# A change to a kernel

A Trainium2 kernel in Tile. Each change is traced through the code before it is run; then its result is given, and at the end why.

## The inputs

The reference program's inputs, by name, type and shape:

~~~text
x: float32 [8, 512, 32, 32]
L0_conv_norm_w: float32 [512]
L0_conv_norm_b: float32 [512]
L0_conv_qkv_w: float32 [1536, 512]
L0_conv_qkv_b: float32 [1536]
L0_conv_proj_w: float32 [512, 512]
L0_conv_proj_b: float32 [512]
L1_conv_gn_gamma: float32 [512]
L1_conv_gn_beta: float32 [512]
L1_conv_wq: float32 [512, 512]
L1_conv_bq: float32 [512]
L1_conv_wk: float32 [512, 512]
L1_conv_bk: float32 [512]
L1_conv_wv: float32 [512, 512]
L1_conv_bv: float32 [512]
L1_conv_wo: float32 [512, 512]
L1_conv_bo: float32 [512]
~~~

## The kernel

This version passes the check below.

~~~python
from contextlib import ExitStack
import concourse.bass as bass
import concourse.tile as tile
from concourse import mybir
from concourse._compat import with_exitstack
from concourse.masks import make_identity
FP = mybir.dt.float32
AF = mybir.ActivationFunctionType
ALU = mybir.AluOpType
AX = mybir.AxisListType
PSUM = bass.MemoryType.PSUM
P = 128
C = 512
NC = C // P
N = 1024
NT = N // P
HALF = 512
HD = 64
GS = 16
GQ0 = 256
GQ1 = 512
EPS = 1e-5
V_NW0, V_NB0, V_BQ0, V_BK0, V_BV0, V_BP0 = (NC * i for i in range(6))
V_NW1, V_NB1, V_BQ1, V_BK1, V_BV1, V_BO1 = (NC * i for i in range(6, 12))
@with_exitstack
def two_attention_blocks(
    ctx: ExitStack,
    tc: tile.TileContext,
    x: bass.AP,
    w_qkv0: bass.AP,
    w_proj0: bass.AP,
    w_q1: bass.AP,
    w_k1: bass.AP,
    w_v1: bass.AP,
    w_o1: bass.AP,
    vectors: bass.AP,
    out: bass.AP,
):
    nc = tc.nc
    B = x.shape[0]
    const = ctx.enter_context(tc.tile_pool(name="const", bufs=1))
    xpool = ctx.enter_context(tc.tile_pool(name="x", bufs=2 * NC))
    hpool = ctx.enter_context(tc.tile_pool(name="h", bufs=NC))
    qkpool = ctx.enter_context(tc.tile_pool(name="qk", bufs=NC))
    vpool = ctx.enter_context(tc.tile_pool(name="v", bufs=NT))
    ppool = ctx.enter_context(tc.tile_pool(name="p", bufs=3))
    ptpool = ctx.enter_context(tc.tile_pool(name="pt", bufs=2))
    small = ctx.enter_context(tc.tile_pool(name="small", bufs=4))
    ps_s = ctx.enter_context(tc.tile_pool(name="ps_s", bufs=2, space=PSUM))
    ps_1 = ctx.enter_context(tc.tile_pool(name="ps_1", bufs=4, space=PSUM))
    def load_x(b):
        src = x[b].rearrange("(cc p) h w -> cc p (h w)", p=P)
        xs = []
        for cc in range(NC):
            t = xpool.tile([P, N], FP, tag="x", name=f"x_{b}_{cc}")
            nc.sync.dma_start(t, src[cc])
            xs.append(t)
        return xs
    xs_next = load_x(0)
    vec = const.tile([P, 12 * NC], FP, tag="vec", name="vec")
    nc.sync.dma_start(vec, vectors)
    def load_w(src, name, queue):
        t = const.tile([P, NC, src.shape[1]], FP, tag=name, name=name)
        queue.dma_start(t, src.rearrange("(cc p) o -> p cc o", p=P))
        return t
    wv0 = load_w(w_qkv0[:, 2 * C : 3 * C], "wv0", nc.scalar)
    wq0 = load_w(w_qkv0[:, 0:C], "wq0", nc.sync)
    wk0 = load_w(w_qkv0[:, C : 2 * C], "wk0", nc.scalar)
    wp0 = load_w(w_proj0, "wp0", nc.sync)
    wv1 = load_w(w_v1, "wv1", nc.sync)
    wq1 = load_w(w_q1, "wq1", nc.sync)
    wk1 = load_w(w_k1, "wk1", nc.sync)
    wo1 = load_w(w_o1, "wo1", nc.sync)
    ident = const.tile([P, P], FP, tag="ident", name="ident")
    make_identity(nc, ident)
    in_group = const.tile([P, P // GS, GS], FP, tag="in_group", name="in_group")
    nc.gpsimd.memset(in_group, 1.0 / GS)
    nc.gpsimd.affine_select(
        out=in_group, in_=in_group, pattern=[[-GS, P // GS], [0, GS]],
        compare_op=ALU.is_ge, fill=0.0, base=0, channel_multiplier=1,
    )
    nc.gpsimd.affine_select(
        out=in_group, in_=in_group, pattern=[[GS, P // GS], [0, GS]],
        compare_op=ALU.is_ge, fill=0.0, base=GS - 1, channel_multiplier=-1,
    )
    in_sample = const.tile([P, P], FP, tag="in_sample", name="in_sample")
    nc.gpsimd.memset(in_sample, 1.0 / C)
    minus_half = const.tile([P, NC], FP, tag="minus_half", name="minus_half")
    nc.gpsimd.memset(minus_half, -0.5)
    turn = [0]
    def evacuate(dst, src):
        turn[0] += 1
        if turn[0] % 2:
            nc.vector.tensor_copy(dst, src)
        else:
            nc.scalar.copy(dst, src)
    def evacuate_plus(dst, src, bias):
        turn[0] += 1
        if turn[0] % 2:
            nc.vector.tensor_scalar(dst, src, bias, None, ALU.add)
        else:
            nc.scalar.activation(dst, src, AF.Identity, bias=bias)
    def average(stat, layer, name):
        ps = ps_1.tile([P, HALF], FP, tag="ps1", name=f"ps_{name}")
        mean = small.tile([P, NC], FP, tag="mean", name=f"mean_{name}")
        if layer == 0:
            nc.tensor.matmul(
                ps[:, :NC], in_group.rearrange("p g s -> p (g s)"), stat, start=True, stop=True
            )
        else:
            for to in range(NC):
                for of in range(NC):
                    nc.tensor.matmul(
                        ps[:, to : to + 1], in_sample, stat[:, of : of + 1],
                        start=of == 0, stop=of == NC - 1,
                    )
        nc.vector.tensor_copy(mean, ps[:, :NC])
        return mean
    def norm(xs, layer, weight, bias, name):
        stat = small.tile([P, 2, NC], FP, tag="stat", name=f"stat_{name}")
        for cc in range(NC):
            part = small.tile([P, N // HALF, 6], FP, tag="part", name=f"part_{name}_{cc}")
            for i in range(N // HALF):
                nc.vector.bn_stats(part[:, i, :], xs[cc][:, i * HALF : (i + 1) * HALF])
            nc.vector.bn_aggr(stat[:, :, cc], part.rearrange("p i s -> p (i s)"))
        mean = average(stat[:, 0, :], layer, f"m_{name}")
        spread = small.tile([P, NC], FP, tag="spread", name=f"spread_{name}")
        nc.vector.tensor_tensor(spread, stat[:, 0, :], mean, ALU.subtract)
        nc.vector.tensor_tensor(spread, spread, spread, ALU.mult)
        nc.vector.tensor_tensor(spread, spread, stat[:, 1, :], ALU.add)
        var = average(spread, layer, f"v_{name}")
        rstd = small.tile([P, NC], FP, tag="rstd", name=f"rstd_{name}")
        nc.vector.tensor_scalar(rstd, var, EPS, None, ALU.add)
        nc.gpsimd.tensor_tensor(rstd, rstd, minus_half, ALU.pow)
        scale = small.tile([P, NC], FP, tag="scale", name=f"scale_{name}")
        nc.vector.tensor_tensor(scale, rstd, vec[:, weight : weight + NC], ALU.mult)
        shift = small.tile([P, NC], FP, tag="shift", name=f"shift_{name}")
        nc.vector.tensor_tensor(shift, mean, scale, ALU.mult)
        nc.vector.tensor_tensor(shift, vec[:, bias : bias + NC], shift, ALU.subtract)
        hs = []
        for cc in range(NC):
            h = hpool.tile([P, N], FP, tag="h", name=f"h_{name}_{cc}")
            if cc % 2:
                nc.scalar.activation(
                    h, xs[cc], AF.Identity, bias=shift[:, cc : cc + 1], scale=scale[:, cc : cc + 1]
                )
            else:
                nc.vector.tensor_scalar(
                    h, xs[cc], scale[:, cc : cc + 1], shift[:, cc : cc + 1], ALU.mult, ALU.add
                )
            hs.append(h)
        return hs
    def channels(hs, w, oc, half, name):
        ps = ps_1.tile([P, HALF], FP, tag="ps1", name=f"ps_{name}_{oc}_{half}")
        for cc in range(NC):
            nc.tensor.matmul(
                ps, w[:, cc, oc * P : (oc + 1) * P], hs[cc][:, half * HALF : (half + 1) * HALF],
                start=cc == 0, stop=cc == NC - 1,
            )
        return ps
    def make_q(hs, w, oc, bias, factor, name):
        t = qkpool.tile([P, N], FP, tag="q", name=f"q_{name}_{oc}")
        for half in range(N // HALF):
            ps = channels(hs, w, oc, half, f"q_{name}")
            nc.vector.tensor_scalar(
                t[:, half * HALF : (half + 1) * HALF], ps, vec[:, bias + oc : bias + oc + 1],
                factor, ALU.add, ALU.mult,
            )
        return t
    def make_k(hs, w, oc, bias, name):
        t = qkpool.tile([P, N], FP, tag="k", name=f"k_{name}_{oc}")
        for half in range(N // HALF):
            ps = channels(hs, w, oc, half, f"k_{name}")
            nc.scalar.activation(
                t[:, half * HALF : (half + 1) * HALF], ps, AF.Identity,
                bias=vec[:, bias + oc : bias + oc + 1],
            )
        return t
    def make_v(hs, w, name):
        vs = []
        for nt in range(NT):
            t = vpool.tile([P, C], FP, tag="v", name=f"v_{name}_{nt}")
            ps = ps_1.tile([P, HALF], FP, tag="ps1", name=f"ps_v_{name}_{nt}")
            for cc in range(NC):
                nc.tensor.matmul(
                    ps, hs[cc][:, nt * P : (nt + 1) * P], w[:, cc, :],
                    start=cc == 0, stop=cc == NC - 1,
                )
            evacuate(t, ps)
            vs.append(t)
        return vs
    def softmax_of(pairs, qt, name):
        s = ps_s.tile([P, N], FP, tag="s", name=f"s_{name}")
        for half in range(N // HALF):
            cols = slice(half * HALF, (half + 1) * HALF)
            for i, (q, k) in enumerate(pairs):
                nc.tensor.matmul(
                    s[:, cols], q[:, qt * P : (qt + 1) * P], k[:, cols],
                    start=i == 0, stop=i == len(pairs) - 1,
                )
        low = small.tile([P, 1], FP, tag="low", name=f"low_{name}")
        nc.vector.tensor_reduce(low, s, AX.X, ALU.max, negate=True)
        p = ppool.tile([P, N], FP, tag="p", name=f"p_{name}")
        total = small.tile([P, 1], FP, tag="total", name=f"total_{name}")
        nc.scalar.activation(p, s, AF.Exp, bias=low, accum_out=total)
        inv = small.tile([P, 1], FP, tag="inv", name=f"inv_{name}")
        nc.vector.reciprocal(inv, total)
        nc.gpsimd.tensor_scalar(p, p, inv, 1.0, ALU.mult, ALU.mult)
        return p
    def transpose_to(dst, p, name):
        for g in range(2):
            ps = ps_1.tile([P, HALF // P, P], FP, tag="ps1", name=f"ps_t_{name}_{g}")
            for i in range(HALF // P):
                kt = g * (HALF // P) + i
                nc.tensor.transpose(ps[:, i, :], p[:, kt * P : (kt + 1) * P], ident)
            evacuate(dst[:, g * (HALF // P) : (g + 1) * (HALF // P), :], ps)
    def attend(units, first, then, last):
        ahead, behind = [], None
        for i in range(len(units) + 2):
            if i < len(units):
                ahead.append(first(*units[i]))
            if i < 2:
                continue
            ends = then(*units[i - 2], ahead[i - 2])
            ahead[i - 2] = None
            if behind is not None:
                last(*behind)
            behind = ends
        if behind is not None:
            last(*behind)
    def attention0(hs, b):
        vs = make_v(hs, wv0, f"0_{b}")
        qs = [make_q(hs, wq0, oc, V_BQ0, HD**-0.5, f"0_{b}") for oc in range(NC)]
        ks = [make_k(hs, wk0, oc, V_BK0, f"0_{b}") for oc in range(NC)]
        pts = {}
        os = [None] * NC
        def first(pair, group, qt, j):
            rows = slice(j * HD, (j + 1) * HD)
            return softmax_of([(qs[pair][rows, :], ks[pair][rows, :])], qt, f"0_{b}_{pair}_{qt}_{j}")
        def then(pair, group, qt, j, p):
            if (pair, group) not in pts:
                pts[pair, group] = ptpool.tile(
                    [P, 2, NT, GQ0], FP, tag="pt", name=f"pt_0_{b}_{pair}_{group}"
                )
            at = qt * P - group * GQ0
            transpose_to(pts[pair, group][:, j, :, at : at + P], p, f"0_{b}_{pair}_{qt}_{j}")
            return (pair, group) if (j, at) == (1, GQ0 - P) else None
        def last(pair, group):
            pt = pts.pop((pair, group))
            if os[pair] is None:
                os[pair] = hpool.tile([P, N], FP, tag="h", name=f"o_0_{b}_{pair}")
            ps = ps_1.tile([P, HALF], FP, tag="ps1", name=f"ps_o_0_{b}_{pair}_{group}")
            for kt in range(NT):
                for j in range(2):
                    c0 = pair * P + j * HD
                    nc.tensor.matmul(
                        ps[j * HD : (j + 1) * HD, :GQ0], vs[kt][:, c0 : c0 + HD], pt[:, j, kt, :],
                        start=kt == 0, stop=kt == NT - 1,
                    )
            evacuate_plus(
                os[pair][:, group * GQ0 : (group + 1) * GQ0], ps[:, :GQ0],
                vec[:, V_BV0 + pair : V_BV0 + pair + 1],
            )
        per = GQ0 // P
        units = [
            (pair, group, group * per + i, j)
            for pair in range(NC) for group in range(N // GQ0) for i in range(per) for j in range(2)
        ]
        attend(units, first, then, last)
        return os
    def attention1(hs, b):
        qs = [make_q(hs, wq1, oc, V_BQ1, C**-0.5, f"1_{b}") for oc in range(NC)]
        ks = [make_k(hs, wk1, oc, V_BK1, f"1_{b}") for oc in range(NC)]
        vs = make_v(hs, wv1, f"1_{b}")
        pts = {}
        os = [None] * NC
        def first(group, qt):
            return softmax_of(list(zip(qs, ks)), qt, f"1_{b}_{qt}")
        def then(group, qt, p):
            if group not in pts:
                pts[group] = ptpool.tile([P, NT, GQ1], FP, tag="pt", name=f"pt_1_{b}_{group}")
            at = qt * P - group * GQ1
            transpose_to(pts[group][:, :, at : at + P], p, f"1_{b}_{qt}")
            return (group,) if at == GQ1 - P else None
        def last(group):
            pt = pts.pop(group)
            for oc in range(NC):
                if os[oc] is None:
                    os[oc] = hpool.tile([P, N], FP, tag="h", name=f"o_1_{b}_{oc}")
                ps = ps_1.tile([P, HALF], FP, tag="ps1", name=f"ps_o_1_{b}_{oc}_{group}")
                for kt in range(NT):
                    nc.tensor.matmul(
                        ps, vs[kt][:, oc * P : (oc + 1) * P], pt[:, kt, :],
                        start=kt == 0, stop=kt == NT - 1,
                    )
                evacuate_plus(
                    os[oc][:, group * GQ1 : (group + 1) * GQ1], ps,
                    vec[:, V_BV1 + oc : V_BV1 + oc + 1],
                )
        per = GQ1 // P
        attend([(qt // per, qt) for qt in range(NT)], first, then, last)
        return os
    def project(xs, os, w, bias, name):
        for oc in range(NC):
            for half in range(N // HALF):
                cols = slice(half * HALF, (half + 1) * HALF)
                ps = channels(os, w, oc, half, name)
                nc.vector.scalar_tensor_tensor(
                    xs[oc][:, cols], ps, vec[:, bias + oc : bias + oc + 1], xs[oc][:, cols],
                    ALU.add, ALU.add,
                )
    for b in range(B):
        xs = xs_next
        if b + 1 < B:
            xs_next = load_x(b + 1)
        os = attention0(norm(xs, 0, V_NW0, V_NB0, f"0_{b}"), b)
        project(xs, os, wp0, V_BP0, f"p_0_{b}")
        os = attention1(norm(xs, 1, V_NW1, V_NB1, f"1_{b}"), b)
        project(xs, os, wo1, V_BO1, f"p_1_{b}")
        dst = out[b].rearrange("(cc p) h w -> cc p (h w)", p=P)
        for cc in range(NC):
            nc.sync.dma_start(dst[cc], xs[cc])
def kernel(**inputs):
    import numpy as np
    import concourse.bacc as bacc
    from concourse.bass_utils import run_bass_kernel_spmd
    def transposed(name):
        return np.ascontiguousarray(np.asarray(inputs[name]).T)
    names = [
        "L0_conv_norm_w", "L0_conv_norm_b", "L0_conv_qkv_b", "L0_conv_proj_b",
        "L1_conv_gn_gamma", "L1_conv_gn_beta", "L1_conv_bq", "L1_conv_bk", "L1_conv_bv",
        "L1_conv_bo",
    ]
    packed = np.concatenate([np.asarray(inputs[n]).reshape(-1, P) for n in names])
    arrays = {
        "x": np.ascontiguousarray(inputs["x"]),
        "w_qkv0": transposed("L0_conv_qkv_w"),
        "w_proj0": transposed("L0_conv_proj_w"),
        "w_q1": transposed("L1_conv_wq"),
        "w_k1": transposed("L1_conv_wk"),
        "w_v1": transposed("L1_conv_wv"),
        "w_o1": transposed("L1_conv_wo"),
        "vectors": np.ascontiguousarray(packed.T),
    }
    nc = bacc.Bacc("TRN2", target_bir_lowering=False, num_devices=1)
    args = [
        nc.dram_tensor(f"in_{n}", a.shape, mybir.dt.from_np(a.dtype), kind="ExternalInput").ap()
        for n, a in arrays.items()
    ]
    args.append(nc.dram_tensor("out", arrays["x"].shape, FP, kind="ExternalOutput").ap())
    with tile.TileContext(nc) as tc:
        two_attention_blocks(tc, *args)
    r = run_bass_kernel_spmd(nc, [{f"in_{n}": a for n, a in arrays.items()}], core_ids=[0])
    return r.results[0]["out"]
~~~

## The check

Each version is built for the chip and then run in the instruction-level simulator with its race detector on. The run must end, and the outputs must be finite and agree with the reference within bounds. A version can fail by a data race, a semaphore race, a deadlock, NaN or inf, wrong values, a read of memory that it has not written, or a refusal by the build. The simulator fills memory that was never written with NaN and refuses most reads of bytes that still belong to an earlier tile. Tile gives a tile its slot at its first write; tiles of one tag take their slots in the order in which the code first writes them, while other ready work may be reordered; a deadlock over slots is found when the kernel is built.

## Change 1, to the kernel above

~~~diff
--- before.py
+++ after.py
@@ -9,6 +9,7 @@
 ALU = mybir.AluOpType
 AX = mybir.AxisListType
 PSUM = bass.MemoryType.PSUM
+PE = mybir.EngineType.PE
 P = 128
 C = 512
 NC = C // P
@@ -20,12 +21,14 @@
 GQ0 = 256
 GQ1 = 512
 EPS = 1e-5
+SUM_LEAST, SUM_MOST = 1e-15, 1e18
 V_NW0, V_NB0, V_BQ0, V_BK0, V_BV0, V_BP0 = (NC * i for i in range(6))
 V_NW1, V_NB1, V_BQ1, V_BK1, V_BV1, V_BO1 = (NC * i for i in range(6, 12))
 @with_exitstack
 def two_attention_blocks(
     ctx: ExitStack,
     tc: tile.TileContext,
+    flag: bass.AP,
     x: bass.AP,
     w_qkv0: bass.AP,
     w_proj0: bass.AP,
@@ -43,8 +46,8 @@
     hpool = ctx.enter_context(tc.tile_pool(name="h", bufs=NC))
     qkpool = ctx.enter_context(tc.tile_pool(name="qk", bufs=NC))
     vpool = ctx.enter_context(tc.tile_pool(name="v", bufs=NT))
-    ppool = ctx.enter_context(tc.tile_pool(name="p", bufs=3))
-    ptpool = ctx.enter_context(tc.tile_pool(name="pt", bufs=2))
+    ppool = ctx.enter_context(tc.tile_pool(name="p", bufs=6))
+    accpool = ctx.enter_context(tc.tile_pool(name="acc", bufs=2))
     small = ctx.enter_context(tc.tile_pool(name="small", bufs=4))
     ps_s = ctx.enter_context(tc.tile_pool(name="ps_s", bufs=2, space=PSUM))
     ps_1 = ctx.enter_context(tc.tile_pool(name="ps_1", bufs=4, space=PSUM))
@@ -57,6 +60,335 @@
             xs.append(t)
         return xs
     xs_next = load_x(0)
+    vec = const.tile([P, 12 * NC], FP, tag="vec", name="vec")
+    nc.sync.dma_start(vec, vectors)
+    def load_w(src, name, queue):
+        t = const.tile([P, NC, src.shape[1]], FP, tag=name, name=name)
+        queue.dma_start(t, src.rearrange("(cc p) o -> p cc o", p=P))
+        return t
+    wv0 = load_w(w_qkv0[:, 2 * C : 3 * C], "wv0", nc.scalar)
+    wq0 = load_w(w_qkv0[:, 0:C], "wq0", nc.sync)
+    wk0 = load_w(w_qkv0[:, C : 2 * C], "wk0", nc.scalar)
+    wp0 = load_w(w_proj0, "wp0", nc.sync)
+    wq1 = load_w(w_q1, "wq1", nc.sync)
+    wk1 = load_w(w_k1, "wk1", nc.sync)
+    wv1 = load_w(w_v1, "wv1", nc.sync)
+    wo1 = load_w(w_o1, "wo1", nc.sync)
+    in_group = const.tile([P, P // GS, GS], FP, tag="in_group", name="in_group")
+    nc.gpsimd.memset(in_group, 1.0 / GS)
+    nc.gpsimd.affine_select(
+        out=in_group, in_=in_group, pattern=[[-GS, P // GS], [0, GS]],
+        compare_op=ALU.is_ge, fill=0.0, base=0, channel_multiplier=1,
+    )
+    nc.gpsimd.affine_select(
+        out=in_group, in_=in_group, pattern=[[GS, P // GS], [0, GS]],
+        compare_op=ALU.is_ge, fill=0.0, base=GS - 1, channel_multiplier=-1,
+    )
+    in_sample = const.tile([P, P], FP, tag="in_sample", name="in_sample")
+    nc.gpsimd.memset(in_sample, 1.0 / C)
+    minus_half = const.tile([P, NC], FP, tag="minus_half", name="minus_half")
+    nc.gpsimd.memset(minus_half, -0.5)
+    ones = const.tile([P, P], FP, tag="ones", name="ones")
+    nc.gpsimd.memset(ones, 1.0)
+    most = const.tile([P, HALF], FP, tag="most", name="most")
+    nc.gpsimd.memset(most, 1.0)
+    least = const.tile([P, HALF], FP, tag="least", name="least")
+    nc.gpsimd.memset(least, 1.0)
+    turn = [0]
+    def evacuate(dst, src):
+        turn[0] += 1
+        if turn[0] % 2:
+            nc.vector.tensor_copy(dst, src)
+        else:
+            nc.scalar.copy(dst, src)
+    def average(stat, layer, name):
+        ps = ps_1.tile([P, HALF], FP, tag="ps1", name=f"ps_{name}")
+        mean = small.tile([P, NC], FP, tag="mean", name=f"mean_{name}")
+        if layer == 0:
+            nc.tensor.matmul(
+                ps[:, :NC], in_group.rearrange("p g s -> p (g s)"), stat, start=True, stop=True
+            )
+        else:
+            for to in range(NC):
+                for of in range(NC):
+                    nc.tensor.matmul(
+                        ps[:, to : to + 1], in_sample, stat[:, of : of + 1],
+                        start=of == 0, stop=of == NC - 1,
+                    )
+        nc.vector.tensor_copy(mean, ps[:, :NC])
+        return mean
+    def norm(xs, layer, weight, bias, name):
+        stat = small.tile([P, 2, NC], FP, tag="stat", name=f"stat_{name}")
+        for cc in range(NC):
+            part = small.tile([P, N // HALF, 6], FP, tag="part", name=f"part_{name}_{cc}")
+            for i in range(N // HALF):
+                nc.vector.bn_stats(part[:, i, :], xs[cc][:, i * HALF : (i + 1) * HALF])
+            nc.vector.bn_aggr(stat[:, :, cc], part.rearrange("p i s -> p (i s)"))
+        mean = average(stat[:, 0, :], layer, f"m_{name}")
+        spread = small.tile([P, NC], FP, tag="spread", name=f"spread_{name}")
+        nc.vector.tensor_tensor(spread, stat[:, 0, :], mean, ALU.subtract)
+        nc.vector.tensor_tensor(spread, spread, spread, ALU.mult)
+        nc.vector.tensor_tensor(spread, spread, stat[:, 1, :], ALU.add)
+        var = average(spread, layer, f"v_{name}")
+        rstd = small.tile([P, NC], FP, tag="rstd", name=f"rstd_{name}")
+        nc.vector.tensor_scalar(rstd, var, EPS, None, ALU.add)
+        nc.gpsimd.tensor_tensor(rstd, rstd, minus_half, ALU.pow)
+        scale = small.tile([P, NC], FP, tag="scale", name=f"scale_{name}")
+        nc.vector.tensor_tensor(scale, rstd, vec[:, weight : weight + NC], ALU.mult)
+        shift = small.tile([P, NC], FP, tag="shift", name=f"shift_{name}")
+        nc.vector.tensor_tensor(shift, mean, scale, ALU.mult)
+        nc.vector.tensor_tensor(shift, vec[:, bias : bias + NC], shift, ALU.subtract)
+        hs = []
+        for cc in range(NC):
+            h = hpool.tile([P, N], FP, tag="h", name=f"h_{name}_{cc}")
+            if cc % 2:
+                nc.scalar.activation(
+                    h, xs[cc], AF.Identity, bias=shift[:, cc : cc + 1], scale=scale[:, cc : cc + 1]
+                )
+            else:
+                nc.vector.tensor_scalar(
+                    h, xs[cc], scale[:, cc : cc + 1], shift[:, cc : cc + 1], ALU.mult, ALU.add
+                )
+            hs.append(h)
+        return hs
+    def channels(hs, w, oc, half, name):
+        ps = ps_1.tile([P, HALF], FP, tag="ps1", name=f"ps_{name}_{oc}_{half}")
+        for cc in range(NC):
+            nc.tensor.matmul(
+                ps, w[:, cc, oc * P : (oc + 1) * P], hs[cc][:, half * HALF : (half + 1) * HALF],
+                start=cc == 0, stop=cc == NC - 1,
+            )
+        return ps
+    def make_q(hs, w, oc, bias, name):
+        t = qkpool.tile([P, N], FP, tag="q", name=f"q_{name}_{oc}")
+        for half in range(N // HALF):
+            ps = channels(hs, w, oc, half, f"q_{name}")
+            nc.vector.tensor_scalar(
+                t[:, half * HALF : (half + 1) * HALF], ps, vec[:, bias + oc : bias + oc + 1],
+                None, ALU.add,
+            )
+        return t
+    def make_k(hs, w, oc, bias, name):
+        t = qkpool.tile([P, N], FP, tag="k", name=f"k_{name}_{oc}")
+        for half in range(N // HALF):
+            ps = channels(hs, w, oc, half, f"k_{name}")
+            nc.scalar.activation(
+                t[:, half * HALF : (half + 1) * HALF], ps, AF.Identity,
+                bias=vec[:, bias + oc : bias + oc + 1],
+            )
+        return t
+    def make_v(hs, w, name):
+        vs = []
+        for nt in range(NT):
+            t = vpool.tile([P, C], FP, tag="v", name=f"v_{name}_{nt}")
+            ps = ps_1.tile([P, HALF], FP, tag="ps1", name=f"ps_v_{name}_{nt}")
+            for cc in range(NC):
+                nc.tensor.matmul(
+                    ps, hs[cc][:, nt * P : (nt + 1) * P], w[:, cc, :],
+                    start=cc == 0, stop=cc == NC - 1,
+                )
+            evacuate(t, ps)
+            vs.append(t)
+        return vs
+    def bias_through(w, v_bias, bias, name):
+        t = const.tile([P, NC], FP, tag=name, name=name)
+        ps = ps_1.tile([P, HALF], FP, tag="ps1", name=f"ps_{name}")
+        for oc in range(NC):
+            for cc in range(NC):
+                nc.tensor.matmul(
+                    ps[:, oc : oc + 1], w[:, cc, oc * P : (oc + 1) * P],
+                    vec[:, v_bias + cc : v_bias + cc + 1], start=cc == 0, stop=cc == NC - 1,
+                )
+        nc.vector.tensor_tensor(t, ps[:, :NC], vec[:, bias : bias + NC], ALU.add)
+        return t
+    def exponentials(s, factor, acc, first, name):
+        p = ppool.tile([P, 2, HALF], FP, tag="p", name=f"p_{name}")
+        nc.scalar.activation(p, s, AF.Exp, scale=factor)
+        if first is not None:
+            nc.vector.tensor_tensor(acc, first, p, ALU.add)
+        return p
+    def one_over(ps, name):
+        inv = accpool.tile([P, HALF], FP, tag="inv", name=f"inv_{name}")
+        nc.vector.reciprocal(inv, ps)
+        nc.gpsimd.tensor_tensor(most, most, inv, ALU.max)
+        nc.gpsimd.tensor_tensor(least, least, inv, ALU.min)
+        return inv
+    def attention0(hs, b):
+        vs = make_v(hs, wv0, f"0_{b}")
+        qs = [make_q(hs, wq0, oc, V_BQ0, f"0_{b}") for oc in range(NC)]
+        ks = [make_k(hs, wk0, oc, V_BK0, f"0_{b}") for oc in range(NC)]
+        os = [None] * NC
+        accs, sums = {}, {}
+        def scores(pair, g, kt):
+            name = f"0_{b}_{pair}_{g}_{kt}"
+            s = ps_s.tile([P, 2, HALF], FP, tag="s", name=f"s_{name}")
+            for j in range(2):
+                rows = slice(j * HD, (j + 1) * HD)
+                nc.tensor.matmul(
+                    s[:, j, :], ks[pair][rows, kt * P : (kt + 1) * P],
+                    qs[pair][rows, g * HALF : (g + 1) * HALF], start=True, stop=True,
+                )
+            if kt == 1:
+                first, accs[pair, g] = accs[pair, g], accpool.tile(
+                    [P, 2, HALF], FP, tag="acc", name=f"acc_{name}"
+                )
+            else:
+                first = accs.get((pair, g))
+            p = exponentials(s, HD**-0.5, accs.get((pair, g)), first, name)
+            if kt == 0:
+                accs[pair, g] = p
+            return p
+        def values(pair, g, kt, p):
+            if kt == 0:
+                sums[pair, g] = ps_1.tile([P, HALF], FP, tag="ps1", name=f"ps_o_0_{b}_{pair}_{g}")
+            for j in range(2):
+                c0 = pair * P + j * HD
+                nc.tensor.matmul(
+                    sums[pair, g][j * HD : (j + 1) * HD, :], vs[kt][:, c0 : c0 + HD], p[:, j, :],
+                    start=kt == 0, stop=kt == NT - 1,
+                )
+        def divide(pair, g):
+            name = f"0_{b}_{pair}_{g}"
+            ps = ps_1.tile([P, HALF], FP, tag="ps1", name=f"ps_sum_{name}")
+            for j in range(2):
+                nc.tensor.matmul(
+                    ps[j * HD : (j + 1) * HD, :], ones[:, :HD], accs[pair, g][:, j, :],
+                    start=True, stop=True,
+                )
+            inv = one_over(ps, name)
+            if os[pair] is None:
+                os[pair] = hpool.tile([P, N], FP, tag="h", name=f"o_0_{b}_{pair}")
+            nc.vector.tensor_tensor(
+                os[pair][:, g * HALF : (g + 1) * HALF], sums.pop((pair, g)), inv, ALU.mult
+            )
+        units = [(pair, g, kt) for pair in range(NC) for g in range(2) for kt in range(NT)]
+        ps = []
+        for i in range(len(units) + 3):
+            if i < len(units):
+                ps.append(scores(*units[i]))
+            if 2 <= i < len(units) + 2:
+                values(*units[i - 2], ps[i - 2])
+                ps[i - 2] = None
+            if i >= 3 and units[i - 3][2] == NT - 1:
+                divide(*units[i - 3][:2])
+        return os
+    def attention1(hs, b):
+        qs = [make_q(hs, wq1, oc, V_BQ1, f"1_{b}") for oc in range(NC)]
+        ks = [make_k(hs, wk1, oc, V_BK1, f"1_{b}") for oc in range(NC)]
+        vs = make_v(hs, wv1, f"1_{b}")
+        os = [hpool.tile([P, N], FP, tag="h", name=f"o_1_{b}_{oc}") for oc in range(NC)]
+        accs = {}
+        def scores(g, kt2):
+            name = f"1_{b}_{g}_{kt2}"
+            s = ps_s.tile([P, 2, HALF], FP, tag="s", name=f"s_{name}")
+            for j in range(2):
+                kt = 2 * kt2 + j
+                for cc in range(NC):
+                    nc.tensor.matmul(
+                        s[:, j, :], ks[cc][:, kt * P : (kt + 1) * P],
+                        qs[cc][:, g * HALF : (g + 1) * HALF], start=cc == 0, stop=cc == NC - 1,
+                    )
+            if kt2 == 1:
+                first, accs[g] = accs[g], accpool.tile(
+                    [P, 2, HALF], FP, tag="acc", name=f"acc_{name}"
+                )
+            else:
+                first = accs.get(g)
+            p = exponentials(s, C**-0.5, accs.get(g), first, name)
+            if kt2 == 0:
+                accs[g] = p
+            return p
+        def values(g, ps):
+            inv = None
+            for oc in range(NC):
+                o = ps_1.tile([P, HALF], FP, tag="ps1", name=f"ps_o_1_{b}_{oc}_{g}")
+                for kt in range(NT):
+                    nc.tensor.matmul(
+                        o, vs[kt][:, oc * P : (oc + 1) * P], ps[kt // 2][:, kt % 2, :],
+                        start=kt == 0, stop=kt == NT - 1,
+                    )
+                if inv is None:
+                    t = ps_1.tile([P, HALF], FP, tag="ps1", name=f"ps_sum_1_{b}_{g}")
+                    for j in range(2):
+                        nc.tensor.matmul(t, ones, accs[g][:, j, :], start=j == 0, stop=j == 1)
+                    inv = one_over(t, f"1_{b}_{g}")
+                nc.vector.tensor_tensor(
+                    os[oc][:, g * HALF : (g + 1) * HALF], o, inv, ALU.mult
+                )
+        ps0 = [scores(0, kt2) for kt2 in range(NT // 2)]
+        ps1 = [scores(1, 0), scores(1, 1)]
+        values(0, ps0)
+        ps1 += [scores(1, 2), scores(1, 3)]
+        values(1, ps1)
+        return os
+    def project(xs, os, w, bias, name):
+        for oc in range(NC):
+            for half in range(N // HALF):
+                cols = slice(half * HALF, (half + 1) * HALF)
+                ps = channels(os, w, oc, half, name)
+                nc.vector.scalar_tensor_tensor(
+                    xs[oc][:, cols], ps, bias[:, oc : oc + 1], xs[oc][:, cols], ALU.add, ALU.add
+                )
+    with tc.manual_schedule(engines={PE}):
+        bias0 = bias1 = None
+        for b in range(B):
+            xs = xs_next
+            if b + 1 < B:
+                xs_next = load_x(b + 1)
+            os = attention0(norm(xs, 0, V_NW0, V_NB0, f"0_{b}"), b)
+            if bias0 is None:
+                bias0 = bias_through(wp0, V_BV0, V_BP0, "bias0")
+                bias1 = bias_through(wo1, V_BV1, V_BO1, "bias1")
+            project(xs, os, wp0, bias0, f"p_0_{b}")
+            os = attention1(norm(xs, 1, V_NW1, V_NB1, f"1_{b}"), b)
+            project(xs, os, wo1, bias1, f"p_1_{b}")
+            dst = out[b].rearrange("(cc p) h w -> cc p (h w)", p=P)
+            for cc in range(NC):
+                nc.sync.dma_start(dst[cc], xs[cc])
+        good = small.tile([P, 2], FP, tag="good", name="good")
+        nc.vector.tensor_reduce(good[:, 0:1], most, AX.X, ALU.max)
+        nc.vector.tensor_reduce(good[:, 1:2], least, AX.X, ALU.min)
+        nc.vector.tensor_scalar(good[:, 0:1], good[:, 0:1], 1.0 / SUM_LEAST, None, ALU.is_le)
+        nc.vector.tensor_scalar(good[:, 1:2], good[:, 1:2], 1.0 / SUM_MOST, None, ALU.is_ge)
+        nc.vector.tensor_tensor(good[:, 0:1], good[:, 0:1], good[:, 1:2], ALU.mult)
+        ps = ps_1.tile([P, HALF], FP, tag="ps1", name="ps_good")
+        nc.tensor.matmul(ps[:, 0:1], ones, good[:, 0:1], start=True, stop=True)
+        nc.vector.tensor_copy(flag, ps[0:1, 0:1])
+@with_exitstack
+def with_maxima(
+    ctx: ExitStack,
+    tc: tile.TileContext,
+    x: bass.AP,
+    w_qkv0: bass.AP,
+    w_proj0: bass.AP,
+    w_q1: bass.AP,
+    w_k1: bass.AP,
+    w_v1: bass.AP,
+    w_o1: bass.AP,
+    vectors: bass.AP,
+    out: bass.AP,
+):
+    nc = tc.nc
+    B = x.shape[0]
+    const = ctx.enter_context(tc.tile_pool(name="m_const", bufs=1))
+    xpool = ctx.enter_context(tc.tile_pool(name="m_x", bufs=NC))
+    hpool = ctx.enter_context(tc.tile_pool(name="m_h", bufs=NC))
+    qkpool = ctx.enter_context(tc.tile_pool(name="m_qk", bufs=NC))
+    vpool = ctx.enter_context(tc.tile_pool(name="m_v", bufs=NT))
+    ppool = ctx.enter_context(tc.tile_pool(name="m_p", bufs=3))
+    ptpool = ctx.enter_context(tc.tile_pool(name="m_pt", bufs=2))
+    small = ctx.enter_context(tc.tile_pool(name="m_small", bufs=4))
+    ps_s = ctx.enter_context(tc.tile_pool(name="m_ps_s", bufs=2, space=PSUM))
+    ps_1 = ctx.enter_context(tc.tile_pool(name="m_ps_1", bufs=4, space=PSUM))
+    rows = x.rearrange("b (cc p) h w -> (b cc) p (h w)", p=P)
+    out_rows = out.rearrange("b (cc p) h w -> (b cc) p (h w)", p=P)
+    def load_x(b):
+        xs = []
+        for cc in range(NC):
+            t = xpool.tile([P, N], FP, tag="x", name=f"x_{cc}")
+            nc.sync.dma_start(t, rows[bass.ds(b * NC + cc, 1)].rearrange("o p n -> p (o n)"))
+            xs.append(t)
+        return xs
     vec = const.tile([P, 12 * NC], FP, tag="vec", name="vec")
     nc.sync.dma_start(vec, vectors)
     def load_w(src, name, queue):
@@ -309,17 +641,16 @@
                     xs[oc][:, cols], ps, vec[:, bias + oc : bias + oc + 1], xs[oc][:, cols],
                     ALU.add, ALU.add,
                 )
-    for b in range(B):
-        xs = xs_next
-        if b + 1 < B:
-            xs_next = load_x(b + 1)
-        os = attention0(norm(xs, 0, V_NW0, V_NB0, f"0_{b}"), b)
-        project(xs, os, wp0, V_BP0, f"p_0_{b}")
-        os = attention1(norm(xs, 1, V_NW1, V_NB1, f"1_{b}"), b)
-        project(xs, os, wo1, V_BO1, f"p_1_{b}")
-        dst = out[b].rearrange("(cc p) h w -> cc p (h w)", p=P)
-        for cc in range(NC):
-            nc.sync.dma_start(dst[cc], xs[cc])
+    with tc.For_i(0, B, 1) as b:
+        xs = load_x(b)
+        os = attention0(norm(xs, 0, V_NW0, V_NB0, "0"), "m")
+        project(xs, os, wp0, V_BP0, "p_0")
+        os = attention1(norm(xs, 1, V_NW1, V_NB1, "1"), "m")
+        project(xs, os, wo1, V_BO1, "p_1")
+        for cc in range(NC):
+            nc.sync.dma_start(
+                out_rows[bass.ds(b * NC + cc, 1)].rearrange("o p n -> p (o n)"), xs[cc]
+            )
 def kernel(**inputs):
     import numpy as np
     import concourse.bacc as bacc
@@ -349,6 +680,11 @@
     ]
     args.append(nc.dram_tensor("out", arrays["x"].shape, FP, kind="ExternalOutput").ap())
     with tile.TileContext(nc) as tc:
-        two_attention_blocks(tc, *args)
+        with tc.tile_pool(name="flag", bufs=1) as pool:
+            flag = pool.tile([1, 1], mybir.dt.int32, tag="flag", name="flag")
+            two_attention_blocks(tc, flag, *args)
+            within = nc.values_load(flag[0:1, 0:1], min_val=0, max_val=P)
+            with tc.If(within < P):
+                with_maxima(tc, *args)
     r = run_bass_kernel_spmd(nc, [{f"in_{n}": a for n, a in arrays.items()}], core_ids=[0])
     return r.results[0]["out"]
~~~

### Trace

**Step 1. The diff, hunk by hunk.**
- Constants: adds `PE`, `SUM_LEAST`, `SUM_MOST`; the function gains `flag`.
- Pools: `p` 3 to 6 slots, `pt` removed, `acc` added (tags `acc`, `inv`, 2 slots each).
- Constant tiles: `ident` leaves; `ones`, `most`, `least`, later `bias0`, `bias1` enter.
- `make_q` loses its factor; `bias_through`, `exponentials`, `one_over` are new.
- `attention0` and `attention1` compute scores with keys on partitions, without transposes or maxima.
- `project` takes a folded bias tile; the main loop stands under `tc.manual_schedule(engines={PE})`.
- The tail reduces `most` and `least` to one int32 in `flag`.
- `with_maxima` is the old algorithm, with `m_` pools, 4 `x` slots and `tc.For_i`.
- `kernel` opens the `flag` pool, loads the value and puts the old algorithm under `tc.If(within < P)`.

**Step 2. Does SBUF hold the fast path?** Bytes per partition:
- Constants: eight weights at 8192 = 65536; `vec` 192; `in_group`, `in_sample`, `ones` 1536; `most`, `least` 4096; `minus_half`, `bias0`, `bias1` padded to 96. Sum 71456.
- `x` 32768, `h` 16384, `q` and `k` 32768, `v` 16384, `p` 24576.
- `acc` 8192 and `inv` 4096.
- Small: seven tags at 32 and `part` at 64, times 4 = 1152. `flag` 32.

The total is 207808. The Trainium skill's SBUF page leaves about 208 KiB, so about 5,000 bytes remain. The function's ExitStack closes its pools before `with_maxima`. That one holds 67296 + 16384 + 16384 + 32768 + 16384 + 12288 + 32768 + 1408 = 195680, plus `flag`. Both fit.

**Step 3. PSUM banks.** `s` is `[P, 2, HALF]`, 4096 bytes or two banks, times 2; `ps1` is one bank times 4. Eight banks in all, and `s[:, j, :]` lies in exactly one bank. `with_maxima` takes eight again after the first eight are released.

**Step 4. Can the score matmuls of the two heads collide?** `rows` 0 to 63 and 64 to 127 use different row tiles. The PSUM page warns of different row tiles writing one bank. Head 0 writes the first bank of `s`, head 1 the second, in both slots. Reuse of a slot gives each bank the same row tile within attention0. In `values` both heads contract 128 partitions and write rows 0 to 63 and 64 to 127 of one bank: different column tiles and disjoint quadrants. Each head's `start=kt == 0` clears only its own two quadrants, so head 1 does not erase head 0's bits.

**Step 5. Orientation.** `ks` [64, 128] is stationary and `qs` [64, 512] moves, giving [128 keys, 512 queries]. `vs[kt][:, c0:c0+HD]` against `p[:, j, :]` gives [64 channels, 512 queries]. The contraction covers keys, so no transpose is missing. The factor left out of q returns as `scale=factor` in Exp.

**Step 6. Is the running sum right on the first trips?** kt=0: `accs.get` is None, no add, then `accs = p0`. kt=1: the right-hand side evaluates first, so `first` is p0 and the entry becomes the new tile; the add writes p0+p1. kt=2: `first` and `acc` are the same tile, an exact in-place add. kt=7 adds the last. Attention1 does this over kt2 0 to 3, with both halves holding keys, and its two `ones` matmuls accumulate both halves. Attention0 keeps the halves apart as heads and fills both 64-row blocks of `ps_sum`, so `reciprocal` reads only written rows.

**Step 7. With PE in program order, can slots lock in attention0?** At i=10 the code issues scores(group 1, kt 2), values(group 1, kt 0), then divide(group 0). Live `ps1` tiles are sums 0, sums 1 and ps_sum 0: three of four. The next group's sums takes the fourth, and the following ps_sum takes the slot freed by divide 0. `acc` holds groups 0 and 1; group 2 asks at its kt=1, after divide 0. For `s`, scores i needs exp i-2; that exp needs `p` i-8, read by an earlier values. No PE instruction waits on a later one.

**Step 8. The same for attention1.** Four `ps0` and two `ps1` tiles fill exactly six `p` slots. `values(0, ps0)` comes before scores(1,2), whose exp needs slot 0. Is `ps0[0]` read by something later? Its add precedes, and its last matmul is in values(0). `acc` needs two. In values(0), o0, sum, o1 and o2 fill `ps1`; o3 waits for a freed bank, which follows from matmuls already issued. Values(1) repeats this after its four exps.

**Step 9. The `h` slots.** Norm's four tiles are last read by q, k and v matmuls, all issued before the first divide or values. The four outputs then take their slots, and `project` reads them before the next norm. Attention1's early `tile()` calls claim nothing before the first write. The eight `x` slots cover the current and next sample.

**Step 10. Operands.** Each output multiply has one PSUM input and `inv` in SBUF. GpSimd touches `most`, `least` and `inv`, all SBUF and all written; both extremes start from memsets. Exp reads two PSUM banks, which are fp32. `project` has one PSUM tensor.

**Step 11. The folded bias.** Normalized weights sum to one, so the value bias passes through as W·bv. `bias_through` contracts four chunks into each column and adds the projection bias. Its groups run one after another in one bank; a later start clears bits, not finished data. `bias0` and `bias1` are written before their projects.

**Step 12. The flag.** Where sums lie in range, each partition yields 1·1; the ones matmul gives 128, exact in int32. `most` must be at most 1e15 and `least` at least 1e-18, so the comparisons point the right way. `within < 128` is false and the old path is skipped. An overflowing sum would send the run there, but inf would have appeared; the inputs are not printed, though normalized activations make it unlikely.

**Step 13. The old path as built code.** `rows` and `out_rows` index b·4+cc over B·4 blocks, correct for each sample. Loads stand inside the loop, so no tile crosses an iteration except constants. Names such as `vec` and `wv0` recur in another pool; the builder's treatment of repeated names is unseen, as are the internals of `manual_schedule` and `values_load`.

**Step 14. Weighing.** No fault follows from the printed lines. The riskiest new access is the `p` slot taken by scores(1, 2) in attention1, closed by `values(0, ps0)` standing before it. What remains is builder behaviour at the branch and the range of the scores. The forecast is a pass.

Verdict before the run: it passes the check (chance of passing: 78 in 100).

### Result

The version was refused by the build.

~~~text
AssertionError: tensor_tensor on nc.gpsimd: max with in0 dt.float32, in1 dt.float32 and out dt.float32 has no Pool-engine datapath: with a floating-point out the Pool engine runs only pow, or add, subtract and mult on floating-point inputs (neuron-cc: NCC_IBIR766 "the Pool engine only supports pow/add/subtract/mult for float TensorTensor", or NCC_IXCG966 / NCC_IXCG083 when in0 is a 32- or 64-bit integer); use nc.vector.tensor_tensor
  line 338, in two_attention_blocks: os = attention0(norm(xs, 0, V_NW0, V_NB0, f"0_{b}"), b)
  line 273, in attention0: divide(*units[i - 3][:2])
  line 258, in divide: inv = one_over(ps, name)
  line 213, in one_over: nc.gpsimd.tensor_tensor(most, most, inv, ALU.max)
~~~

## Trying a fix

The build stops while the first divide of attention0 is emitted. `one_over` calls `nc.gpsimd.tensor_tensor(most, most, inv, ALU.max)` with fp32 inputs and an fp32 output. The message says that, with a floating-point output, the Pool engine runs only pow, or add, subtract and mult on floating-point inputs; max has no datapath there. Change 1 introduced this line. Step 10 asked only whether the operands lie in SBUF and are written. The next line, with `ALU.min` on `least`, is the same slip and would be refused next. The other printed GpSimd `tensor_tensor` calls use pow and stay. A repair can keep both running extremes on an engine that has max and min; the message names `nc.vector.tensor_tensor`, and all operands are fp32 tiles of equal shape starting at partition 0.

~~~diff
--- before.py
+++ after.py
@@ -211,6 +211,6 @@
         inv = accpool.tile([P, HALF], FP, tag="inv", name=f"inv_{name}")
         nc.vector.reciprocal(inv, ps)
-        nc.gpsimd.tensor_tensor(most, most, inv, ALU.max)
-        nc.gpsimd.tensor_tensor(least, least, inv, ALU.min)
+        nc.vector.tensor_tensor(most, most, inv, ALU.max)
+        nc.vector.tensor_tensor(least, least, inv, ALU.min)
         return inv
     def attention0(hs, b):
~~~

Both extremes now run on VectorE, which takes max and min on fp32. No tile, slot or byte is added; the release of each `inv` depends on two Vector reads in place of two GpSimd reads, and neither waits on later work. The remaining risk lies in code that the build had not reached: `bias_through`, attention1, the flag tail, `values_load`, and the loop with `bass.ds` under `tc.If`. Nothing printed speaks against these, so a pass is likelier than not. Chance of passing: 80 in 100.

The patched version passed the check.

The pass confirms that with both calls on VectorE the build accepts the version and the outputs stay within bounds; it was not run on a chip. The patch cures the fault: both extremes and their limits are kept. It gives up running them on GpSimd beside VectorE. The output does not say whether the flag skipped `with_maxima`. The two calls were not tested separately, and no third float max or min is printed on `nc.gpsimd`.

## Why change 1 failed

The rule that decides the case comes from the message: an operation on the Pool engine must be one that it runs for the dtypes given, wherever its operands lie. The Trainium skill's GPSIMD page names max in its elementwise row and objects only on speed; the message is stricter. Before the change the one Pool `tensor_tensor` was the pow on `rstd`, which is allowed.

On a chip. The build refuses this version, so no program exists and nothing reaches a chip.

The trace in hindsight. Step 10 stopped short: "GpSimd touches `most`, `least` and `inv`, all SBUF and all written" is true, but it tested memory space and initialization and left the legality of the operations unasked.

The diff showed what was needed to ask: two new `nc.gpsimd.tensor_tensor` calls, tiles of type `FP`, and operations that no Pool `tensor_tensor` of the passing kernel used. The only printed precedent was `ALU.pow` on `rstd`. It should have left the question open, not closed.

Step 14 consequently ranked a `p` slot as the riskiest access and left the new Pool operations out of its remaining doubts, so its sentence "What remains is builder behaviour at the branch and the range of the scores" and its forecast of a pass were false. The SBUF totals of step 2, 207808 and 195680 bytes, and the slot indices of step 7 recount correctly. The doubts of step 13 about repeated names, `manual_schedule` and `values_load` brought no refusal: the patched version keeps all three and passed.

To carry over. When a change adds a tensor_tensor on `nc.gpsimd`, check the ALU operation together with the input and output dtypes, not only where the operands lie: with a floating-point output only pow, or add, subtract and mult on floating-point inputs, are accepted there, and any other operation, such as max or min, is refused.
